# Transformer block with linear attention, shared expert and top-two experts

A Trainium2 kernel in raw Bass, and a series of changes to it. Each change is traced through the code, then its result is given.

The kernel takes 8192 tokens in 16 blocks of four 128-token tiles. For each block `act` normalises `xin`, `pe` projects it into `p_q0` and `p_q1`, and `dve` and `pool` form the attention sums, `pool` taking one whole tile and the last `POOL_HEADS` heads of the other three. One trip of the loop works on the attention of block `c`, the projections and routing of block `c - 1`, and the finish of block `c - 2`, while `pool` scatters routed rows into `rows_sorted`. After the blocks, 136 sorted tiles are loaded into `xg`, run through their experts and added into `out`. Five instruction streams run side by side, ordered only by semaphores and by the `Chain` counters with which `dve` and `pool` wait for their own steps.

## The inputs

The reference program's inputs, by name, type and shape:

~~~text
L0_attn_q_x: float32 [16, 512, 256]
L0_attn_ln1_w: float32 [256]
L0_attn_ln1_b: float32 [256]
L0_attn_wq: float32 [256, 256]
L0_attn_bq: float32 [256]
L0_attn_wk: float32 [256, 256]
L0_attn_bk: float32 [256]
L0_attn_wv: float32 [256, 256]
L0_attn_bv: float32 [256]
L0_attn_wo: float32 [256, 256]
L0_attn_bo: float32 [256]
L0_attn_ln2_w: float32 [256]
L0_attn_ln2_b: float32 [256]
L0_attn_fc_w: float32 [256, 1024]
L0_attn_fc_b: float32 [1024]
L0_attn_proj_w: float32 [1024, 256]
L0_attn_proj_b: float32 [256]
L0_ffn_gate_w: float32 [8, 256]
L0_ffn_w_up: float32 [8, 768, 256]
L0_ffn_w_down: float32 [8, 256, 384]
L0_ffn_sg_gate: float32 [384, 256]
L0_ffn_sg_up: float32 [384, 256]
L0_ffn_sg_down: float32 [256, 384]
~~~

## The kernel

This version passes the check below. Parts that the changes do not touch are left out, as marked.

~~~python
from contextlib import ExitStack
import concourse.bass as bass
from concourse import mybir
FP32 = mybir.dt.float32
BF16 = mybir.dt.bfloat16
INT32 = mybir.dt.int32
UINT32 = mybir.dt.uint32
ALU = mybir.AluOpType
ACT = mybir.ActivationFunctionType
AX = mybir.AxisListType
P = 128
TOKENS = 16 * 512
D = 256
KC = D // P
HEADS = 16
HD = D // HEADS
MLP = 4 * D
FCH = MLP // P
EXPERTS = 8
HALF = 384
HCH = HALF // P
TPB = 4
BLOCK = TPB * P
BLOCKS = TOKENS // BLOCK
EPS = 1e-5
REGION = TOKENS + P
SORTED_TILES = 2 * TOKENS // P + EXPERTS
SPARE_TILES = EXPERTS
ROW = D + 4
C_TOK, C_W0, C_W1, C_E0 = D, D + 1, D + 2, D + 3
EXW = KC * 2 * HALF + HCH * D
POOL_TILE = 3
POOL_HEADS = 4
DVE_HEADS = HEADS - POOL_HEADS
ORDER = (POOL_TILE, 0, 1, 2)
POOL_STEPS, DVE_STEPS = 23, 82
HE = HD + 1
def build(nc, x, wqkv, b_tok, ln1w, ln1b, ln2w, ln2b, wo, fc_w, fc_b, proj_w, gate_w, sg_up, sg_down,
          experts, out):
    ctx = ExitStack()
    with ctx:
        def sb(name, shape, dt=FP32):
            return ctx.enter_context(nc.sbuf_tensor(name, shape, dt))
        def sem(name):
            return ctx.enter_context(nc.semaphore(name))
        x_blk = x.rearrange("(b t p) d -> b p t d", t=TPB, p=P)
        out_blk = out[0:TOKENS, :].rearrange("(b t p) d -> b p t d", t=TPB, p=P)
        rows_sorted = nc.dram_tensor("rows_sorted", [EXPERTS * REGION + SPARE_TILES * P, ROW], FP32,
                                     kind="Internal").ap()
        wqkv_sb = sb("wqkv_sb", [P, KC, 3 * D])
        wo_sb = sb("wo_sb", [P, KC, D])
# ... lines 52 to 83 left out
        rows = sb("rows", [P, TPB, ROW])
        sg_g = hid[:, 0:HCH, :]
        sg_u = hid[:, HCH:2 * HCH, :]
        hnorm = hid[:, FCH - 2:FCH, :].rearrange("p a (t d) -> p (a t) d", d=D)
        st6 = sb("st6", [P, TPB, 6])
        mv_a = sb("mv_a", [P, TPB, 2])
        sq_a = sb("sq_a", [P, 2, TPB])
        rs_a = sb("rs_a", [P, 3, TPB])
        a_scale = sb("a_scale", [P, 2, TPB])
        mv_b = sb("mv_b", [P, TPB, 2])
        sq_b = sb("sq_b", [P, TPB])
        rs_b = sb("rs_b", [P, 2, TPB])
        den = sb("den", [P, HEADS])
        act_tmp = sb("act_tmp", [P, 4])
        top_v = sb("top_v", [P, TPB, 8])
        top_i = sb("top_i", [P, TPB, 8], UINT32)
        iota_e = sb("iota_e", [P, EXPERTS])
        iota_r = sb("iota_r", [P, EXPERTS])
        first2 = sb("first2", [P, 2, TPB])
        gap = sb("gap", [P, TPB])
# ... lines 104 to 110 left out
        tok = sb("tok", [P, TPB])
        pad_row = sb("pad_row", [P, ROW])
        pad_at = sb("pad_at", [P, EXPERTS], INT32)
        iota_p = sb("iota_p", [P, 1])
        tok_i = [sb(f"tok_i{j}", [P, 1], INT32) for j in range(2)]
# ... lines 116 to 129 left out
        iota_k = prod_pool[:, 1024:1024 + SORTED_TILES]
        bias_hi = prod_pool[:, 0:5 * D // 2].bitcast(BF16)
        yg = [prod_pool[:, j * D:(j + 1) * D] for j in range(2)]
        def bank(name):
            return ctx.enter_context(nc.psum_tensor(name, [P, 512], FP32))
        p_xT, p_q0, p_q1, p_core, p_b0, p_b1, p_b2, p_b3 = (
            bank(n) for n in ("p_xT", "p_q0", "p_q1", "p_core", "p_b0", "p_b1", "p_b2", "p_b3"))
        shared_bank = (p_b0, p_b2, p_b3)
        LOGITS, RANKS = 0, 2 * TPB * EXPERTS
        gate_bank, up_bank, y_bank = (p_q0, p_b0), (p_q1, p_b1), (p_b2, p_b3)
        weights_in = [sem(f"weights_in{j}") for j in range(3)]
        experts_in = sem("experts_in")
        pool_const = sem("pool_const")
        const_ready = sem("const_ready")
        tmp_ready = sem("tmp_ready")
        bias_ready = sem("bias_ready")
        xin_loaded = sem("xin_loaded")
        ln1_var = sem("ln1_var")
        ln1_std = sem("ln1_std")
        ln1_scale = sem("ln1_scale")
        xhat_ready = sem("xhat_ready")
        scale_ready = sem("scale_ready")
# ... lines 152 to 155 left out
        feat_ready = sem("feat_ready")
        pool_v_used = sem("pool_v_used")
        pool_qkv = sem("pool_qkv")
        share_ready = sem("share_ready")
# ... lines 160 to 217 left out
        def wait(eng, s, value):
            if not isinstance(value, int) or value > 0:
                eng.wait_ge(s, value)
        def stand_alone(eng):
            eng.sem_inc(waits_passed, 1)
        class Chain:
            def __init__(self, eng, s):
                self.eng, self.s, self.base, self.n = eng, s, 0, 0
            def __call__(self, ins):
                self.later(ins)
                self.sync()
            def later(self, ins):
                self.n += 1
                ins.then_inc(self.s, 1)
                return self.n
            def reached(self, n):
                self.eng.wait_ge(self.s, self.base + n)
            def sync(self):
                self.eng.wait_ge(self.s, self.base + self.n)
            def enter(self, done, per_round):
                self.before, self.per_round = self.base + self.n, per_round
                self.base, self.n = self.before + done * per_round, 0
            def leave(self, rounds):
                assert self.n == self.per_round, f"{self.n} steps in a round"
                self.base, self.n = self.before + rounds * self.per_round, 0
        def announce(eng, ins, s, value):
            ins.then_inc(s, 1)
            eng.wait_ge(s, value)
        FIRST, LAST = 3, BLOCKS
        block = ctx.enter_context(nc.Block())
        @block.sync
        def _(sp):
            sp.dma_start(xin[:], x_blk[0]).then_inc(xin_loaded, 16)
            for dst, src in ((wqkv_sb, wqkv), (ln_sb[:, 0, :], ln1w), (ln_sb[:, 1, :], ln1b),
                             (ln_sb[:, 2, :], ln2w), (ln_sb[:, 3, :], ln2b), (fcb_sb, fc_b)):
                sp.dma_start(dst[:] if dst in (wqkv_sb, fcb_sb) else dst, src).then_inc(weights_in[0], 16)
            sp.dma_start(prod[:, 0:5 * D], b_tok.to_broadcast([P, 5 * D])).then_inc(weights_in[0], 16)
            for dst, src in ((wo_sb, wo), (fc_sb, fc_w), (proj_sb, proj_w)):
                sp.dma_start(dst[:], src).then_inc(weights_in[1], 16)
            for dst, src in ((gate_sb, gate_w), (sgup_sb, sg_up), (sgdn_sb, sg_down)):
                sp.dma_start(dst[:], src).then_inc(weights_in[2], 16)
            sp.wait_ge(const_ready, 1)
            sp.dma_start(rows_sorted[EXPERTS * REGION:, :].rearrange("(j p) d -> p j d", p=P),
                         pad_row[:].unsqueeze(1).to_broadcast([P, SPARE_TILES, ROW])
                         ).then_inc(init_stored, 16)
            sp.dma_start(out[TOKENS:TOKENS + P, :], pad_row[:, 0:D]).then_inc(init_stored, 16)
            def body(c, core, stage_b, tail):
                if stage_b:
                    wait(sp, x1_read, c - 1)
                    sp.dma_start(xres[:], x_blk[bass.ds(c - 1, 1)].rearrange("b p t d -> p (b t) d")
                                 ).then_inc(xres_loaded, 16)
                if core and (not isinstance(c, int) or c < BLOCKS - 1):
                    wait(sp, xT_psum, 4 * (c + 1))
                    sp.dma_start(xin[:], x_blk[bass.ds(c + 1, 1)].rearrange("b p t d -> p (b t) d")
                                 ).then_inc(xin_loaded, 16)
                if isinstance(c, int) and c in (1, 2):
                    for e in range((c - 1) * EXPERTS // 2, c * EXPERTS // 2):
                        sp.dma_start(exp_sb[:, e, :], experts[e]).then_inc(experts_in, 16)
                if tail:
                    wait(sp, out_ready, c - 1)
                    sp.dma_start(out_blk[bass.ds(c - 2, 1)].rearrange("b p t d -> p (b t) d"), x1[:]
                                 ).then_inc(out_stored, 16)
            for c in range(FIRST):
                body(c, True, c >= 1, c >= 2)
            with sp.Fori(FIRST, LAST - 1) as c:
                body(c, True, True, True)
            body(BLOCKS - 1, True, True, True)
            body(BLOCKS, False, True, True)
            body(BLOCKS + 1, False, False, True)
            sp.wait_ge(tables_ready, 1)
            sp.wait_ge(init_stored, 32)
            sp.wait_ge(pads_stored, 16 * EXPERTS)
            sp.wait_ge(scattered, 16 * 2 * TPB * BLOCKS)
            def load(k, j):
                row = sp.value_load(tab_row[0:1, bass.ds(k, 1)], min_val=0,
                                    max_val=EXPERTS * REGION + (SPARE_TILES - 1) * P)
                wait(sp, gT_psum, k - 1)
                wait(sp, xg_meta, k - 1)
                sp.dma_start(xg[j], rows_sorted[bass.ds(row, P), :]).then_inc(xg_loaded[j], 16)
            load(0, 0)
            load(1, 1)
            with sp.Fori(1, SORTED_TILES // 2) as m:
                load(2 * m, 0)
                load(2 * m + 1, 1)
            sp.wait_ge(out_stored, 16 * BLOCKS)
            sp.wait_ge(added, 16 * SORTED_TILES)
        @block.gpsimd
        def _(pool):
            g = nc.gpsimd
            done = Chain(pool, pool_done)
            done(g.memset(ident[:], 0.0))
            g.affine_select(out=ident[:], in_=ident[:], compare_op=ALU.not_equal, fill=1.0, base=0,
# ... lines 310 to 320 left out
            g.iota(iota_p[:], [[0, 1]], base=0, channel_multiplier=1,
                   allow_small_or_imprecise_dtypes=True).then_inc(pool_const, 1)
            def halve_once(at, w, n):
                done(g.tensor_tensor(prod_pool[:, at:at + n * w], prod_pool[:, at:at + n * w],
                                     prod_pool[:, at + n * w:at + 2 * n * w], ALU.add))
            def halve(dst, at=0, first=8):
                w = dst.shape[-1]
                n = first
                while n > 1:
                    halve_once(at, w, n)
                    n //= 2
                return g.tensor_tensor(dst, prod_pool[:, at:at + w], prod_pool[:, at + w:at + 2 * w], ALU.add)
            def heads(c, u):
                wait(pool, share_ready, 3 * c + u)
                n = HD * POOL_HEADS * HE
                at = HEADS * HE * HD // 2
                done(g.tensor_tensor(
                    prod_pool[:, at:at + n].rearrange("p (d h e) -> p d h e", d=HD, e=HE),
                    fq[u % 2][:, DVE_HEADS:, :].rearrange("p h d -> p d h").unsqueeze(3)
                    .to_broadcast([P, HD, POOL_HEADS, HE]),
                    kvT_pool[:].rearrange("p e d -> p d e").unsqueeze(2)
                    .to_broadcast([P, HD, POOL_HEADS, HE]), ALU.mult))
                announce(pool, halve(qkv[u % 2][:, DVE_HEADS:, :].rearrange("p h e -> p (h e)"), at),
                         share_done, 3 * c + u)
            def scatter(c):
                wait(pool, slots_ready, c - 1)
                stand_alone(pool)
                done.later(g.tensor_scalar(tok[:], tok[:], float(BLOCK), None, ALU.add))
                done(g.tensor_copy(rows[:, :, C_E0], first2[:, 0, :]))
                stand_alone(pool)
                done(g.tensor_copy(rows[:, :, C_TOK], tok[:]))
                stand_alone(pool)
                for s in range(2):
                    for t in range(TPB):
                        pool.indirect_dma_start(
                            out=rows_sorted[:, :],
                            out_offset=bass.IndirectOffsetOnAxis(
                                ap=slot[:, s * TPB + t:s * TPB + t + 1], axis=0),
                            in_=rows[:, t, :], in_offset=None).then_inc(scattered, 16)
            def gate_shared(c):
                wait(pool, up_taken, 2 * HCH * (c - 1))
                announce(pool, g.tensor_tensor(sg_g, sg_g, sg_u, ALU.mult), shared_h, c - 1)
            def body(c, core, stage_b, tail):
                if tail:
                    gate_shared(c)
                    scatter(c)
                if core:
                    wait(pool, feat_ready, 4 * c + 1)
                    done(g.tensor_tensor(
                        prod_pool[:].rearrange("p (h d e) -> p h d e", h=HEADS, d=HD),
                        fqk_pool[:, 1].unsqueeze(3).to_broadcast([P, HEADS, HD, HE]),
                        v_pool[:].unsqueeze(2).to_broadcast([P, HEADS, HD, HE]), ALU.mult))
                    halve_once(0, HD * HE, 8)
                    heads(c, 1)
                    announce(pool, halve(kv_pool[:].rearrange("p d e -> p (d e)"), first=4), pool_v_used, c + 1)
                if stage_b:
                    wait(pool, xres_loaded, 16 * c)
                    wait(pool, ln2_var, c)
                    announce(pool, g.tensor_tensor(xres[:], xres[:], xmid[:], ALU.add), xsum_ready, c)
                if core:
                    heads(c, 2)
                    done(g.tensor_tensor(
                        prod_pool[:].rearrange("p (d h e) -> p d h e", d=HD, h=HEADS),
                        fqk_pool[:, 0].rearrange("p h d -> p d h").unsqueeze(3)
                        .to_broadcast([P, HD, HEADS, HE]),
                        kv_pool[:].unsqueeze(2).to_broadcast([P, HD, HEADS, HE]), ALU.mult))
                    announce(pool, halve(qkv_pool[:].rearrange("p h e -> p (h e)")), pool_qkv, c + 1)
                    heads(c, 3)
            for c in range(FIRST):
                body(c, True, c >= 1, c >= 2)
            with pool.Fori(FIRST, LAST) as c:
                done.enter(c - FIRST, POOL_STEPS)
                body(c, True, True, True)
                done.leave(LAST - FIRST)
            body(BLOCKS, False, True, True)
            g.iota(iota_k, [[1, SORTED_TILES]], base=0, channel_multiplier=0,
                   allow_small_or_imprecise_dtypes=True).then_inc(pool_const, 1)
            body(BLOCKS + 1, False, False, True)
            pool.wait_ge(pads_at, 1)
            for e in range(EXPERTS):
                pool.indirect_dma_start(out=rows_sorted[:, :],
                                        out_offset=bass.IndirectOffsetOnAxis(ap=pad_at[:, e:e + 1], axis=0),
                                        in_=pad_row[:], in_offset=None).then_inc(pads_stored, 16)
            pool.wait_ge(out_stored, 16 * BLOCKS)
            pool.wait_ge(init_stored, 32)
            def add(k, j):
                pool.wait_ge(y_ready, k + 1)
                wait(pool, added, 16 * k)
                stand_alone(pool)
                pool.indirect_dma_start(out=out[:, :],
                                        out_offset=bass.IndirectOffsetOnAxis(ap=tok_i[j][:], axis=0),
                                        in_=yg[j], in_offset=None, compute_op=ALU.add).then_inc(added, 16)
            add(0, 0)
            add(1, 1)
            with pool.Fori(1, SORTED_TILES // 2) as m:
                add(2 * m, 0)
                add(2 * m + 1, 1)
        @block.scalar
        def _(act):
            a = nc.scalar
            def take_x(c, u):
# ... lines 422 to 427 left out
                ins.then_inc(xnT_ready, 1)
            def take_qkv(c, u):
                n = 4 * c + u
                wait(act, qkv_psum, n + 1)
                wait(act, feat_ready, n)
                a.activation(eqk[:], p_q0[:], ACT.Exp)
                a.activation(rqk[:], p_q0[:], ACT.Relu)
                v = p_q1[:, 0:D].rearrange("p (h e) -> p h e", h=HEADS)
                if u == 0:
                    wait(act, pool_v_used, c)
                    ins = a.activation(v_pool[:, :, 0:HD], v, ACT.Copy)
                else:
                    ins = a.activation(v_dve[u % 2][:].rearrange("p e h -> p h e"), v, ACT.Copy)
                ins.then_inc(qkv_taken, 1)
            def norm(dst, src, scales, ready):
                for t in range(TPB):
                    a.activation(dst(t), src(t), ACT.Identity, bias=scales[:, 1, t:t + 1],
                                 scale=scales[:, 0, t:t + 1]).then_inc(ready, 1)
            def norm_1(b):
                wait(act, ln1_scale, b + 1)
                norm(lambda t: xin[:, t, :], lambda t: xin[:, t, :], rs_a[:, 1:3], xhat_ready)
            def take_pair(c, banks, psum, ready):
                for k, bnk in enumerate(banks):
                    wait(act, psum, KC * (c - 1) + k + 1)
                    a.activation(bT[:, k, :], bnk[:], ACT.Copy).then_inc(ready, 1)
            def take_shared(c, parts):
                for n in parts:
                    wait(act, up_psum, 2 * HCH * (c - 1) + n + 1)
                    dst, func = ((sg_g, ACT.Silu), (sg_u, ACT.Copy))[n % 2]
                    a.activation(dst[:, n // 2, :], shared_bank[n % 3][:], func).then_inc(up_taken, 1)
            def table(func, at=1):
                a.activation(act_tmp[:, at:at + 1], act_tmp[:, 0:1], func)
            def body(c, core, stage_b, tail):
                more = core and (not isinstance(c, int) or c < BLOCKS - 1)
                if core:
                    take_x(c, 2)
                if stage_b:
                    take_pair(c, (p_b0, p_b1), attnT_psum, attnT_ready)
                if core:
                    take_x(c, 3)
                if stage_b:
                    wait(act, xres_loaded, 16 * c)
                    wait(act, scale_ready, c)
                    wait(act, xsum_ready, c - 1)
                    norm(lambda t: xmid[:, t, :], lambda t: xres[:, t, :], a_scale, a_ready)
                if core:
                    table(ACT.Exp, 3)
                    take_qkv(c, 2)
                if stage_b:
                    table(ACT.Sqrt)
                    wait(act, ln2_var, c)
                    a.activation(sq_b[:], sq_b[:], ACT.Sqrt).then_inc(ln2_std, 1)
                    wait(act, ln2_scale, c)
                    wait(act, proj_psum, 2 * (c - 1))
                    norm(lambda t: hnorm[:, t, :], lambda t: xmid[:, t, :], rs_b, h_ready)
                if more:
                    wait(act, ln1_var, c + 2)
                    a.activation(sq_a[:], sq_a[:], ACT.Sqrt).then_inc(ln1_std, 1)
                if stage_b:
                    for k, bnk in enumerate((p_b2, p_b3)):
                        wait(act, hT_psum, KC * (c - 1) + k + 1)
                        a.activation(bT[:, k, :], bnk[:], ACT.Identity, bias=ln_sb[:, 3, k:k + 1],
                                     scale=ln_sb[:, 2, k:k + 1]).then_inc(hT_ready, 1)
                    table(ACT.Gelu)
                    for f in range(FCH):
                        wait(act, fc_psum, FCH * (c - 1) + f + 1)
                        if f == 0:
                            wait(act, down_psum, c - 2)
                        a.activation(hid[:, f, :], (p_b2, p_b3)[f % 2][:], ACT.Gelu,
                                     bias=fcb_sb[:, f:f + 1]).then_inc(gelu_ready, 1)
                if core:
                    take_qkv(c, 3)
                if more:
                    norm_1(c + 1)
# ... lines 502 to 516 left out
                if stage_b:
                    wait(act, gap_ready, c)
                    a.activation(gap_e[:], gap[:], ACT.Exp).then_inc(gap_exp, 1)
                    table(ACT.Silu, 2)
                    take_shared(c, range(3, 2 * HCH))
# ... lines 522 to 525 left out
            norm_1(0)
            act.wait_ge(weights_in[0], 16 * 7)
            take_x(0, 0)
            take_x(0, 1)
# ... lines 530 to 537 left out
            def take_gT(k, j):
                act.wait_ge(gT_psum, k + 1)
                wait(act, gu_psum, k - 1)
                a.activation(xgT[j], p_xT[:, 0:D], ACT.Copy).then_inc(gT_ready, 1)
            def silu(k, j):
                act.wait_ge(gate_psum, k + 1)
                wait(act, hg_ready, k)
                a.activation(hact, gate_bank[j][:, 0:HALF], ACT.Silu).then_inc(g_act, 1)
            def weigh(k, j):
                act.wait_ge(y_psum, k + 1)
                wait(act, w_ready, k + 1)
                wait(act, added, 16 * (k - 1))
                a.activation(yg[j], y_bank[j][:, 0:D], ACT.Copy, scale=w_row[j]).then_inc(y_ready, 1)
# ... lines 551 to 554 left out
            def pair(k, j):
                silu(k, j)
                take_gT(k + 1, 1 - j)
                weigh(k - 1, 1 - j)
# ... lines 559 to 567 left out
        def _(dve):
            v = nc.vector
            done = Chain(dve, dve_done)
            def stats(src, mv):
                for t in range(TPB):
                    done.later(v.bn_stats(st6[:, t, :], src(t)))
                averages(mv)
            def averages(mv):
                done.sync()
                stand_alone(dve)
                for t in range(TPB):
                    done.later(v.bn_aggr(mv[:, t, :], st6[:, t, :]))
                done.sync()
            def ln1_stats(b):
                wait(dve, xin_loaded, 16 * (b + 1))
                stats(lambda t: xin[:, t, :], mv_a)
                done.later(v.tensor_scalar(sq_a[:, 0, :], mv_a[:, :, 1], 1.0, EPS, ALU.mult, ALU.add))
                announce(dve, v.tensor_scalar(sq_a[:, 1, :], mv_a[:, :, 1], 1.0 + EPS, EPS * EPS,
                                              ALU.mult, ALU.add), ln1_var, b + 1)
            def ln1_scales(b):
                wait(dve, ln1_std, b + 1)
                done(v.reciprocal(rs_a[:, 0:2], sq_a[:]))
                announce(dve, v.scalar_tensor_tensor(rs_a[:, 2, :], mv_a[:, :, 0], -1.0, rs_a[:, 1, :],
                                                     ALU.mult, ALU.mult), ln1_scale, b + 1)
            def scales_b(std, scale, c):
                wait(dve, std, c)
                done(v.reciprocal(rs_b[:, 0], sq_b[:]))
                announce(dve, v.scalar_tensor_tensor(rs_b[:, 1, :], mv_b[:, :, 0], -1.0, rs_b[:, 0, :],
                                                     ALU.mult, ALU.mult), scale, c)
            def keep_scales(c):
                wait(dve, a_ready, TPB * c)
                done.later(v.tensor_copy(a_scale[:, 0, :], rs_a[:, 0, :]))
                announce(dve, v.scalar_tensor_tensor(a_scale[:, 1, :], mv_a[:, :, 0], -1.0, rs_a[:, 0, :],
                                                     ALU.mult, ALU.mult), scale_ready, c + 1)
# ... lines 602 to 617 left out
            def kv_products(u):
                done.later(v.tensor_reduce(kvT[:, HD, :], fkT, AX.X, ALU.add))
                done.later(v.tensor_tensor(
                    prod[:, 0:HD * HD * HEADS].rearrange("p (e d h) -> p e d h", e=HD, d=HD),
                    fkT.unsqueeze(1).to_broadcast([P, HD, HD, HEADS]),
                    v_dve[u % 2][:].unsqueeze(2).to_broadcast([P, HD, HD, HEADS]), ALU.mult))
            def kv_sums(half):
                n = HD * HD // 2
                done.later(v.tensor_reduce(
                    p_core[:, kv_first + half * n:kv_first + (half + 1) * n],
                    prod[:, half * n * HEADS:(half + 1) * n * HEADS].rearrange("p (a h) -> p a h", h=HEADS),
                    AX.X, ALU.add))
            def share(c, u):
                done.sync()
                announce(dve, v.tensor_copy(kvT_pool[:], kvT), share_ready, 3 * c + u)
# ... lines 633 to 638 left out
            def q_sums(u):
                done.sync()
                done.later(v.tensor_reduce(
                    qkv[u % 2][:, 0:DVE_HEADS].rearrange("p h e -> p (h e)"),
                    prod[:, 0:DVE_HEADS * HE * HD].rearrange("p (a d) -> p a d", d=HD), AX.X, ALU.add))
            def divide_1(src):
                return done.later(v.tensor_scalar(den[:], src[:, :, HD], 1e-6, None, ALU.add))
            def divide_2(first):
                done.reached(first)
                return done.later(v.reciprocal(den[:], den[:]))
            def divide_3(second, c, t, src):
                done.reached(second)
                return v.tensor_tensor(attn[:, t, :].rearrange("p (h e) -> p h e", h=HEADS),
                                       src[:, :, 0:HD], den[:].unsqueeze(2).to_broadcast([P, HEADS, HD]),
                                       ALU.mult)
# ... lines 654 to 732 left out
            def finish(c):
# ... lines 734 to 736 left out
                announce(dve, v.tensor_tensor(flat[:, 512:1024], flat[:, 512:1024], p_b1[:], ALU.add),
                         out_ready, c - 1)
            def body(c, core, stage_b, tail):
                last = isinstance(c, int) and c >= BLOCKS - 1
                if core:
                    features(c, 1)
                    kv_products(1)
                    done.sync()
                    kv_sums(0)
                if stage_b:
                    residual_1(c)
                if core:
                    keep_scales(c)
                if stage_b:
                    scales_b(ln2_std, ln2_scale, c)
                if core:
                    if not last:
                        ln1_stats(c + 1)
                    kv_sums(1)
                    share(c, 1)
                    q_products(1)
                    if not last:
                        ln1_scales(c + 1)
                    q_sums(1)
                    features(c, 2)
                    kv_products(2)
                if tail:
                    finish(c)
                if core:
                    divide_and_sum(c, 2)
                    share(c, 2)
                    q_products(2)
                    q_sums(2)
                    features(c, 3)
                    kv_products(3)
                if stage_b:
                    residual_2(c)
                    scales_b(ln3_std, ln3_scale, c)
                if core:
                    divide_and_sum(c, 3)
                    share(c, 3)
                    q_products(3)
                    if not last:
                        wait(dve, pool_qkv, c + 1)
                        features(c + 1, 0)
                if stage_b:
                    choose(c)
                if core:
                    q_sums(3)
                    wait(dve, pool_qkv, c + 1)
                    second = divide_2(divide_1(qkv_pool))
                    wait(dve, attnT_psum, KC * c)
                    done(divide_3(second, c, POOL_TILE, qkv_pool))
                    wait(dve, share_done, 3 * c + 3)
                    second = divide_2(divide_1(qkv[1]))
                    announce(dve, divide_3(second, c, 2, qkv[1]), attn_ready, c + 1)
                if stage_b:
                    place(c)
                    weights(c)
            dve.wait_ge(pool_const, 4)
            ln1_stats(0)
            announce(dve, v.memset(act_tmp[:], 0.0), tmp_ready, 1)
            ln1_scales(0)
            dve.wait_ge(weights_in[0], 16 * 7)
            dve.wait_ge(pool_const, 6)
            done(v.memset(bias_bf[:], 0.0))
            for lo, hi in ((0, 3 * D), (3 * D, 5 * D)):
                left, part, high = prod[:, lo:hi], prod[:, 5 * D + lo:5 * D + hi], bias_hi[:, lo:hi]
                for row in (0, 32, 64):
                    ins = v.tensor_copy(bias_bf[row:row + 1, lo:hi], left[row:row + 1, :])
                    if row < 64:
                        done(ins)
                        done(v.tensor_copy(high, left))
                        done(v.tensor_copy(part, high))
                        done(v.tensor_tensor(left, left, part, ALU.subtract))
                if lo == 0:
                    announce(dve, ins, bias_ready, 1)
                else:
                    done(ins)
            done(v.tensor_copy(free_row[:], iota_r[:]))
            done(v.memset(pad_row[:, D:ROW], 0.0))
            done(v.tensor_scalar(pad_row[:, C_TOK:C_TOK + 1], iota_p[:], float(TOKENS), None, ALU.add))
            announce(dve, v.memset(pad_row[:, 0:D], 0.0), const_ready, 1)
            features(0, 0)
            for c in range(FIRST):
                body(c, True, c >= 1, c >= 2)
            with dve.Fori(FIRST, LAST - 1) as c:
                done.enter(c - FIRST, DVE_STEPS)
                body(c, True, True, True)
                done.leave(LAST - 1 - FIRST)
            body(BLOCKS - 1, True, True, True)
            body(BLOCKS, False, True, True)
            announce(dve, v.tensor_scalar(pad_at[:], free_row[:], iota_p[:, 0:1], None, ALU.add), pads_at, 1)
            done(v.tensor_tensor(tiles_f, free_row[:], iota_r[:], ALU.subtract))
            done(v.tensor_scalar(cnt_i, tiles_f, float(P - 1), None, ALU.add))
            done(v.tensor_scalar(cnt_i, cnt_i, P.bit_length() - 1, None, ALU.arith_shift_right))
            done(v.tensor_copy(tiles_f, cnt_i))
            done(v.tensor_copy(tiles_to, tiles_f))
            for e in range(1, EXPERTS):
                done(v.tensor_tensor(tiles_to[:, e:e + 1], tiles_to[:, e:e + 1], tiles_to[:, e - 1:e], ALU.add))
            over = prod[:, 0:SORTED_TILES * EXPERTS].rearrange("p (k e) -> p k e", e=EXPERTS)
            wide = [P, SORTED_TILES, EXPERTS]
            dve.wait_ge(pool_const, 7)
            done(v.tensor_tensor(over, iota_k.unsqueeze(2).to_broadcast(wide),
                                 tiles_to.unsqueeze(1).to_broadcast(wide), ALU.is_ge))
            done(v.tensor_reduce(tab_e, over, AX.X, ALU.add))
            done(v.tensor_scalar(tab_ei, tab_e, float(EXPERTS - 1), None, ALU.min))
            done(v.tensor_tensor(over, over, tiles_f.unsqueeze(1).to_broadcast(wide), ALU.mult))
            done(v.tensor_reduce(tab_first, over, AX.X, ALU.add))
            done(v.tensor_tensor(tab_first, iota_k, tab_first, ALU.subtract))
            done(v.tensor_scalar(tab_first, tab_first, float(P), None, ALU.mult))
            announce(dve, v.scalar_tensor_tensor(tab_row, tab_e, float(REGION), tab_first,
                                                 ALU.mult, ALU.add), tables_ready, 1)
            body(BLOCKS + 1, False, False, True)
            def keep_meta(k, j):
                dve.wait_ge(xg_loaded[j], 16 * (k // 2 + 1) if isinstance(k, int) else 8 * (k - j) + 16)
                announce(dve, v.tensor_copy(meta, xg[j][:, D:ROW]), xg_meta, k + 1)
            def meta_weights(k, j):
                wait(dve, added, 16 * (k - 1))
                tok_c, w0, w1, e0 = (meta[:, i - D:i - D + 1] for i in (C_TOK, C_W0, C_W1, C_E0))
                done.later(v.tensor_copy(tok_i[j][:], tok_c))
                done(v.tensor_tensor(w_tmp[:, 0:1], e0, tab_e[:, bass.ds(k, 1)], ALU.is_equal))
                done(v.scalar_tensor_tensor(w_tmp[:, 1:2], w_tmp[:, 0:1], 0.0, w1, ALU.is_equal, ALU.mult))
                announce(dve, v.scalar_tensor_tensor(w_row[j], w0, w_tmp[:, 0:1], w_tmp[:, 1:2],
                                                     ALU.mult, ALU.add), w_ready, k + 1)
            def gated(k, j):
                dve.wait_ge(g_act, k + 1)
                dve.wait_ge(gu_psum, k + 1)
                wait(dve, hgT_psum, k)
                announce(dve, v.tensor_tensor(hg, hact, up_bank[j][:, 0:HALF], ALU.mult), hg_ready, k + 1)
            def take_hT(k, j):
                dve.wait_ge(hgT_psum, k + 1)
                wait(dve, y_psum, k - 1)
                announce(dve, v.tensor_copy(hgT[j], p_core[:, 0:HALF]), hgT_ready, k + 1)
            def tile(k, j):
                keep_meta(k, j)
                gated(k, j)
                take_hT(k, j)
                meta_weights(k, j)
# ... lines 876 to 883 left out
        def _(pe):
            t_ = nc.tensor
            def project_x(c, u, part):
                n = 4 * c + u
                if part == "T":
                    wait(pe, xhat_ready, TPB * (c + 1))
                    wait(pe, xnT_ready, n)
                    for k in range(KC):
                        ins = t_.transpose(p_xT[:, k * P:(k + 1) * P],
                                           xin[:, ORDER[u], k * P:(k + 1) * P], ident[:])
                    ins.then_inc(xT_psum, 1)
                else:
                    wait(pe, xnT_ready, n + 1)
                    wait(pe, qkv_taken, n)
                    parts = ((p_q0, 0, 512), (p_q1, 512, 768))
                    for bnk, lo, hi in parts:
                        for k in range(KC):
                            t_.matmul(bnk[:, 0:hi - lo], xnT[u % 2][:, k, :], wqkv_sb[:, k, lo:hi],
                                      start=k == 0, stop=False)
                    if isinstance(n, int) and n == 0:
                        pe.wait_ge(bias_ready, 1)
                    for bnk, lo, hi in parts:
                        ins = t_.matmul(bnk[:, 0:hi - lo], ones_bf[:], bias_bf[:, lo:hi],
                                        start=False, stop=True)
                    ins.then_inc(qkv_psum, 1)
            def transpose_block(src, banks, ready, tile_ready=None):
                for t in range(TPB):
                    if tile_ready:
                        tile_ready(t)
                    for k, bnk in enumerate(banks):
                        ins = t_.transpose(bnk[:, t * P:(t + 1) * P], src[:, t, k * P:(k + 1) * P], ident[:])
                        if t == TPB - 1:
                            ins.then_inc(ready, 1)
            def to_tokens(src, chunks, w, banks, bias_at, ready, at_last_chunk=None, between=None,
                          per_bank=False):
                for t in range(TPB):
                    o = banks[t // 2][:, (t % 2) * D:(t % 2 + 1) * D]
                    if t >= 2 and between:
                        between(t - 2)
                    for k in range(chunks):
                        if t == 0 and k == chunks - 1 and at_last_chunk:
                            at_last_chunk()
                        ins = t_.matmul(o, src[:, k, t * P:(t + 1) * P], w[:, k, :], start=k == 0,
                                        stop=bias_at is None and k == chunks - 1)
                    if bias_at is not None:
                        ins = t_.matmul(o, ones_bf[:], bias_bf[:, bias_at:bias_at + D], start=False, stop=True)
                    if t % 2 == 1 and (t == TPB - 1 or per_bank):
                        ins.then_inc(ready, 1)
            def body(c, core, stage_b, tail):
                more = core and (not isinstance(c, int) or c < BLOCKS - 1)
                if core:
                    project_x(c, 2, "T")
                if stage_b:
                    wait(pe, attn_ready, c)
                    wait(pe, ranks_read, c - 1)
                    wait(pe, up_taken, 2 * HCH * (c - 1) - 2)
                    transpose_block(attn, (p_b0, p_b1), attnT_psum)
                if core:
                    project_x(c, 3, "T")
                if stage_b:
                    if isinstance(c, int) and c == 1:
                        pe.wait_ge(const_ready, 1)
                        pe.wait_ge(weights_in[1], 16 * 3)
                        pe.wait_ge(weights_in[2], 16 * 3)
                    wait(pe, up_taken, 2 * HCH * (c - 1))
                    wait(pe, attnT_ready, KC * (c - 1) + 1)
                    to_tokens(bT, KC, wo_sb, (p_b2, p_b3), 3 * D, wo_psum,
                              at_last_chunk=lambda: wait(pe, attnT_ready, KC * c))
                if core:
                    project_x(c, 2, "P")
                if tail:
                    wait(pe, shared_h, c - 1)
                    if not stage_b:
                        wait(pe, ranks_read, c - 1)
                    to_tokens(sg_g, HCH, sgdn_sb, (p_b0, p_b1), None, down_psum)
                if stage_b:
                    transpose_block(hnorm, (p_b2, p_b3), hT_psum,
                                    lambda t: wait(pe, h_ready, TPB * (c - 1) + t + 1))
                if core:
                    project_x(c, 3, "P")
                if stage_b:
# ... lines 965 to 987 left out
                if stage_b:
# ... lines 989 to 997 left out
                    for n in range(2 * HCH):
                        if n >= 3:
                            wait(pe, up_taken, 2 * HCH * (c - 1) + n - 2)
                        lo = (n % 2) * HALF + (n // 2) * P
                        for k in range(KC):
# ... lines 1003 to 1014 left out
                        t_.matmul(o, before_bf[:], chosen[:, t, :], start=t == 0, stop=True)
                ins.then_inc(ranks_psum, 1)
            pe.wait_ge(pool_const, 6)
            pe.wait_ge(weights_in[0], 16 * 7)
            project_x(0, 0, "T")
            project_x(0, 1, "T")
            project_x(0, 0, "P")
            project_x(0, 1, "P")
            for c in range(FIRST):
                body(c, True, c >= 1, c >= 2)
            with pe.Fori(FIRST, LAST - 1) as c:
                body(c, True, True, True)
            body(BLOCKS - 1, True, True, True)
            body(BLOCKS, False, True, True)
            body(BLOCKS + 1, False, False, True)
            def expert(k):
                return pe.value_load(tab_ei[0:1, bass.ds(k, 1)], min_val=0, max_val=EXPERTS - 1)
            def exp_w(e, lo, hi):
                return exp_sb[:, bass.ds(e, 1), lo:hi].rearrange("p a n -> p (a n)")
            def gT(k, j):
                pe.wait_ge(xg_loaded[j], 16 * (k // 2 + 1) if isinstance(k, int) else 8 * (k - j) + 16)
                wait(pe, gT_ready, k)
                for c in range(KC):
# ... lines 1038 to 1062 left out
            pe.wait_ge(tables_ready, 1)
            pe.wait_ge(experts_in, 16 * EXPERTS)
            gT(0, 0)
            gate_up(0, 0, expert(0))
# ... lines 1067 to 1084 left out
def kernel(**inputs):
# ... lines 1086 to 1088 left out
    def get(name):
        return np.asarray(inputs["L0_" + name])
    def rows_of(w):
        return w.reshape(-1, P, w.shape[-1]).transpose(1, 0, 2)
# ... lines 1093 to 1116 left out
    for name, a in arrays.items():
        feeds[f"in_{name}"] = np.ascontiguousarray(a)
        args.append(nc.dram_tensor(f"in_{name}", list(a.shape), mybir.dt.from_np(a.dtype),
                                   kind="ExternalInput").ap())
    args.append(nc.dram_tensor("out_rows", [TOKENS + P, D], FP32, kind="ExternalOutput").ap())
# ... lines 1122 to 1125 left out
~~~

## The check

Each version is built for the chip and then run in the instruction-level simulator with its race detector on. The run must end, and the outputs must be finite and agree with the reference within bounds. A version can fail by a data race (a PSUM bank conflict among them), a semaphore race, a deadlock, NaN or inf, wrong values, a read of memory that it has not written, or a refusal by the build. The simulator fills memory that was never written with NaN and refuses most reads of bytes that still belong to an earlier tile.

## Change 1, to the kernel above

~~~diff
--- before.py
+++ after.py
@@ -283,7 +283,10 @@
                 body(c, True, True, True)
             body(BLOCKS - 1, True, True, True)
             body(BLOCKS, False, True, True)
-            body(BLOCKS + 1, False, False, True)
+            sp.wait_ge(pads_at, 1)
+            for e in range(EXPERTS):
+                row = sp.value_load(pad_at[0:1, e:e + 1], min_val=0, max_val=EXPERTS * REGION - P)
+                sp.dma_start(rows_sorted[bass.ds(row, P), :], pad_row[:]).then_inc(pads_stored, 16)
             sp.wait_ge(tables_ready, 1)
             sp.wait_ge(init_stored, 32)
             sp.wait_ge(pads_stored, 16 * EXPERTS)
@@ -296,6 +299,7 @@
                 sp.dma_start(xg[j], rows_sorted[bass.ds(row, P), :]).then_inc(xg_loaded[j], 16)
             load(0, 0)
             load(1, 1)
+            body(BLOCKS + 1, False, False, True)
             with sp.Fori(1, SORTED_TILES // 2) as m:
                 load(2 * m, 0)
                 load(2 * m + 1, 1)
@@ -340,7 +344,7 @@
                     .to_broadcast([P, HD, POOL_HEADS, HE]),
                     kvT_pool[:].rearrange("p e d -> p d e").unsqueeze(2)
                     .to_broadcast([P, HD, POOL_HEADS, HE]), ALU.mult))
-                announce(pool, halve(qkv[u % 2][:, DVE_HEADS:, :].rearrange("p h e -> p (h e)"), at),
+                announce(pool, halve(qkv[u % 2][:, DVE_HEADS:, :].rearrange("p h e -> p (h e)")),
                          share_done, 3 * c + u)
             def scatter(c):
                 wait(pool, slots_ready, c - 1)
@@ -361,7 +365,10 @@
                 wait(pool, up_taken, 2 * HCH * (c - 1))
                 announce(pool, g.tensor_tensor(sg_g, sg_g, sg_u, ALU.mult), shared_h, c - 1)
             def body(c, core, stage_b, tail):
-                if tail:
+                if tail and core:
+                    scatter(c)
+                    gate_shared(c)
+                elif tail:
                     gate_shared(c)
                     scatter(c)
                 if core:
@@ -370,9 +377,8 @@
                         prod_pool[:].rearrange("p (h d e) -> p h d e", h=HEADS, d=HD),
                         fqk_pool[:, 1].unsqueeze(3).to_broadcast([P, HEADS, HD, HE]),
                         v_pool[:].unsqueeze(2).to_broadcast([P, HEADS, HD, HE]), ALU.mult))
-                    halve_once(0, HD * HE, 8)
+                    announce(pool, halve(kv_pool[:].rearrange("p d e -> p (d e)")), pool_v_used, c + 1)
                     heads(c, 1)
-                    announce(pool, halve(kv_pool[:].rearrange("p d e -> p (d e)"), first=4), pool_v_used, c + 1)
                 if stage_b:
                     wait(pool, xres_loaded, 16 * c)
                     wait(pool, ln2_var, c)
@@ -847,6 +853,8 @@
             done(v.tensor_scalar(tab_first, tab_first, float(P), None, ALU.mult))
             announce(dve, v.scalar_tensor_tensor(tab_row, tab_e, float(REGION), tab_first,
                                                  ALU.mult, ALU.add), tables_ready, 1)
+            wait(dve, up_taken, 2 * HCH * BLOCKS)
+            announce(dve, v.tensor_tensor(sg_g, sg_g, sg_u, ALU.mult), shared_h, BLOCKS)
             body(BLOCKS + 1, False, False, True)
             def keep_meta(k, j):
                 dve.wait_ge(xg_loaded[j], 16 * (k // 2 + 1) if isinstance(k, int) else 8 * (k - j) + 16)
~~~

The change adds `sp` pad stores from `pad_at` and a `dve` product into `sg_g`, moves the last `out` store behind two `xg` loads, reorders `pool` work around `heads`, and drops `at` from `halve` there. Two things are to be checked: whether `halve` in `heads` sums the `prod_pool` range its product was written to, and whether the last block's `sg_g` is multiplied by `sg_u` exactly once.

`heads` writes its products to `prod_pool` from `at` = 2176 up to 3264. Called without `at`, `halve` adds columns 0 to 1088, which hold leftovers of the `kv_pool` sum or, in `heads(c, 3)`, of the `qkv_pool` sum. The result is finite and wrong, which shows only when outputs are compared.

In `body(BLOCKS + 1, False, False, True)` on `pool`, `core` is false, so `elif tail` still calls `gate_shared(17)`. `dve` multiplies `sg_g` too; each product waits for `up_taken` 96 and neither waits for the other. That is a second race, but `dve` reaches it 20 steps, each waited for, after its `pads_at` increment.

That increment releases both sets of pad stores. `sp` writes `pad_row` to the 128 rows from `pad_at[0:1, e:e + 1]`, while the remaining `pool` loop scatters `pad_row` to `pad_at[:, e:e + 1]`. `pad_at` is `free_row` plus `iota_p`, so the rows coincide. Neither side waits for `pads_stored` before its stores, and the Trainium skill's page "DMA: Bandwidth & Descriptors" leaves only a completion semaphore to order two DMAs. The writes to `rows_sorted` race, and with 256 increments coming, `sp`'s wait for 128 no longer proves all eight regions filled.

Verdict: it fails with a data race.

Result: the version failed with a data race.

~~~text
RaceCondition: Single-core race (core 0)
WRITE(rows_sorted) without proper synchronization with prior op WRITE(rows_sorted) that updates pads_stored to 16, but this WRITE only waited on pads_stored >= 0. Both are SDMA packets (numbered per (queue, engine) ring, over the whole run, in the order their producers registered them): prior is packets on HWDGE queue of SP (qSPDynamicHW) engines 0,1,2,3,4,5,6,7,8,9,10,11,12,13,14,15 (#70 on engine 0); current is packet #128 on SWDGE queue 0 (qPoolDynamic) engine 0: different DMA queues, and nothing but a waited semaphore orders packets across queues. Remedy: wait the earlier DMA's semaphore b [cut]
[cut]
~~~

## Change 2, to the kernel above

~~~diff
--- before.py
+++ after.py
@@ -142,7 +142,6 @@
         pool_const = sem("pool_const")
         const_ready = sem("const_ready")
         tmp_ready = sem("tmp_ready")
-        bias_ready = sem("bias_ready")
         xin_loaded = sem("xin_loaded")
         ln1_var = sem("ln1_var")
         ln1_std = sem("ln1_std")
@@ -256,6 +255,8 @@
                 sp.dma_start(dst[:], src).then_inc(weights_in[1], 16)
             for dst, src in ((gate_sb, gate_w), (sgup_sb, sg_up), (sgdn_sb, sg_down)):
                 sp.dma_start(dst[:], src).then_inc(weights_in[2], 16)
+            for e in range(EXPERTS):
+                sp.dma_start(exp_sb[:, e, :], experts[e]).then_inc(experts_in, 16)
             sp.wait_ge(const_ready, 1)
             sp.dma_start(rows_sorted[EXPERTS * REGION:, :].rearrange("(j p) d -> p j d", p=P),
                          pad_row[:].unsqueeze(1).to_broadcast([P, SPARE_TILES, ROW])
@@ -270,9 +271,6 @@
                     wait(sp, xT_psum, 4 * (c + 1))
                     sp.dma_start(xin[:], x_blk[bass.ds(c + 1, 1)].rearrange("b p t d -> p (b t) d")
                                  ).then_inc(xin_loaded, 16)
-                if isinstance(c, int) and c in (1, 2):
-                    for e in range((c - 1) * EXPERTS // 2, c * EXPERTS // 2):
-                        sp.dma_start(exp_sb[:, e, :], experts[e]).then_inc(experts_in, 16)
                 if tail:
                     wait(sp, out_ready, c - 1)
                     sp.dma_start(out_blk[bass.ds(c - 2, 1)].rearrange("b p t d -> p (b t) d"), x1[:]
@@ -799,20 +797,15 @@
             ln1_scales(0)
             dve.wait_ge(weights_in[0], 16 * 7)
             dve.wait_ge(pool_const, 6)
+            left = prod[:, 0:5 * D]
+            part = prod[:, 5 * D:10 * D]
             done(v.memset(bias_bf[:], 0.0))
-            for lo, hi in ((0, 3 * D), (3 * D, 5 * D)):
-                left, part, high = prod[:, lo:hi], prod[:, 5 * D + lo:5 * D + hi], bias_hi[:, lo:hi]
-                for row in (0, 32, 64):
-                    ins = v.tensor_copy(bias_bf[row:row + 1, lo:hi], left[row:row + 1, :])
-                    if row < 64:
-                        done(ins)
-                        done(v.tensor_copy(high, left))
-                        done(v.tensor_copy(part, high))
-                        done(v.tensor_tensor(left, left, part, ALU.subtract))
-                if lo == 0:
-                    announce(dve, ins, bias_ready, 1)
-                else:
-                    done(ins)
+            for row in (0, 32, 64):
+                done(v.tensor_copy(bias_bf[row:row + 1, :], left[row:row + 1, :]))
+                if row < 64:
+                    done(v.tensor_copy(bias_hi, left))
+                    done(v.tensor_copy(part, bias_hi))
+                    done(v.tensor_tensor(left, left, part, ALU.subtract))
             done(v.tensor_copy(free_row[:], iota_r[:]))
             done(v.memset(pad_row[:, D:ROW], 0.0))
             done(v.tensor_scalar(pad_row[:, C_TOK:C_TOK + 1], iota_p[:], float(TOKENS), None, ALU.add))
@@ -895,14 +888,10 @@
                 else:
                     wait(pe, xnT_ready, n + 1)
                     wait(pe, qkv_taken, n)
-                    parts = ((p_q0, 0, 512), (p_q1, 512, 768))
-                    for bnk, lo, hi in parts:
+                    for bnk, lo, hi in ((p_q0, 0, 512), (p_q1, 512, 768)):
                         for k in range(KC):
                             t_.matmul(bnk[:, 0:hi - lo], xnT[u % 2][:, k, :], wqkv_sb[:, k, lo:hi],
                                       start=k == 0, stop=False)
-                    if isinstance(n, int) and n == 0:
-                        pe.wait_ge(bias_ready, 1)
-                    for bnk, lo, hi in parts:
                         ins = t_.matmul(bnk[:, 0:hi - lo], ones_bf[:], bias_bf[:, lo:hi],
                                         start=False, stop=True)
                     ins.then_inc(qkv_psum, 1)
@@ -942,7 +931,6 @@
                     project_x(c, 3, "T")
                 if stage_b:
                     if isinstance(c, int) and c == 1:
-                        pe.wait_ge(const_ready, 1)
                         pe.wait_ge(weights_in[1], 16 * 3)
                         pe.wait_ge(weights_in[2], 16 * 3)
                     wait(pe, up_taken, 2 * HCH * (c - 1))
@@ -1018,6 +1006,7 @@
             pe.wait_ge(weights_in[0], 16 * 7)
             project_x(0, 0, "T")
             project_x(0, 1, "T")
+            pe.wait_ge(const_ready, 1)
             project_x(0, 0, "P")
             project_x(0, 1, "P")
             for c in range(FIRST):
~~~

The change builds `bias_bf` in one pass, replaces `bias_ready` with an earlier `const_ready` wait on `pe`, and issues all `exp_sb` loads at the start. Two things are to be checked: whether `dve` can reach `const_ready` without a result that `pe` produces only after that wait, and whether the bytes of `exp_sb` have no other use when the early loads write them.

Up to `const_ready`, `dve` waits for `pool_const`, `xin_loaded` 16, `ln1_std` 1, `weights_in[0]` 112 and its own steps. `act` supplies `ln1_std` ahead of `norm_1(0)`, because `norm_1(0)` waits for the `ln1_scale` that `dve` computes after it; `take_x(0, 0)` comes later still. So nothing `pe` does behind the new wait is needed. Each bias step is closed by `done` over all 1280 columns, and `bias_hi` is 640 words seen as 1280 BF16 values. `const_ready` therefore follows rows 0, 32 and 64, and every bias matmul stands behind it on `pe`.

The printed accesses to `exp_sb` are these loads and `exp_w`, used on `pe` behind `experts_in` 128, which is 8 loads of 16. In the kernel above, the loads are issued in trips 1 and 2 and their data must survive trips 3 to 15, which repeat the same work. No tile a block touches can share those bytes. Start-up stages its bias in `prod` and `prod_pool`, which every attention block uses again, so the early loads overwrite nothing live.

Verdict: it passes the check.

Result: the version passed the check.

## Change 3, to the kernel above

~~~diff
--- before.py
+++ after.py
@@ -942,7 +942,6 @@
                     project_x(c, 3, "T")
                 if stage_b:
                     if isinstance(c, int) and c == 1:
-                        pe.wait_ge(const_ready, 1)
                         pe.wait_ge(weights_in[1], 16 * 3)
                         pe.wait_ge(weights_in[2], 16 * 3)
                     wait(pe, up_taken, 2 * HCH * (c - 1))
@@ -1018,6 +1017,7 @@
             pe.wait_ge(weights_in[0], 16 * 7)
             project_x(0, 0, "T")
             project_x(0, 1, "T")
+            pe.wait_ge(const_ready, 1)
             project_x(0, 0, "P")
             project_x(0, 1, "P")
             for c in range(FIRST):
~~~

The change moves the `const_ready` wait on `pe` from block 1 of `body` to just before `project_x(0, 0, "P")`. Two things are to be checked: whether `dve` reaches its `const_ready` increment without needing any result that `pe` produces after the new wait, and whether every read of `bias_bf[:, 3 * D:5 * D]` in `to_tokens` stays ordered after its writes.

Before its `const_ready` increment, `dve` waits for `pool_const` 4 and 6, `xin_loaded` 16, `ln1_std` 1 and `weights_in[0]` 112, besides its own steps. `sp` issues those loads before its first wait, and `act` gives `ln1_std` ahead of `norm_1(0)`, whose `ln1_scale` depends on it. `features(0, 0)`, which needs the projection, stands behind the increment. On its side `pe` has its waits for `pool_const` and `weights_in[0]`, `project_x(0, 0, "T")` and `project_x(0, 1, "T")` before the new wait. `dve` therefore reaches `const_ready` whether or not `pe` is held, and the later wait for `bias_ready` finds it already at 1.

The second trip of the bias loop, `(3 * D, 5 * D)`, writes columns 768 to 1280 of `bias_bf`. Its steps are closed by `done`, the copy of row 64 by the `else` branch, and the `const_ready` memset is issued after them. Every `to_tokens` call stands in `body`, which `pe` enters after the new wait. Nothing printed lowers the semaphore, so dropping the wait at `c == 1` leaves each bias read behind its writes.

Verdict: it passes the check.

Result: the version passed the check.
